# A change to a kernel

A Trainium2 kernel in raw Bass. Each change is traced through the code before it is run; then its result is given, and at the end why.

## The inputs

The reference program's inputs, by name, type and shape:

~~~text
x: float32 [8, 256, 512]
ctx_2048: float32 [8, 256, 512]
L0_xattn_Wq: float32 [512, 512]
L0_xattn_Wk: float32 [128, 512]
L0_xattn_Wv: float32 [128, 512]
L0_xattn_Wfc: float32 [512, 512]
L0_xattn_bfc: float32 [512]
L0_ffn_gate_w: float32 [32, 512]
L0_ffn_Wg: float32 [32, 512, 192]
L0_ffn_Wu: float32 [32, 512, 192]
L0_ffn_Wd: float32 [32, 192, 512]
L0_ffn_cWg: float32 [16, 512, 128]
L0_ffn_cWu: float32 [16, 512, 128]
L0_ffn_cWd: float32 [16, 128, 512]
~~~

## The kernel

This version passes the check below. Parts that the changes do not touch are left out, as marked.

~~~python
from contextlib import ExitStack
import concourse.bass as bass
from concourse import mybir
ALU = mybir.AluOpType
ACT = mybir.ActivationFunctionType
AX = mybir.AxisListType
F32 = mybir.dt.float32
I32 = mybir.dt.int32
U32 = mybir.dt.uint32
BF16 = mybir.dt.bfloat16
F16 = mybir.dt.float16
P = 128
D = 512
C = D // P
NB, S = 8, 256
TT = S // P
NT = NB * TT
H, G, DH = 32, 8, 16
J = H // 2
EPS = 1e-5
DMA = 16
ROWS_QK = 6 * DH
# ... lines 23 to 29 stand in the diff
STP = 3
VW = 2 * DH
def attention(nc, x_in, ctx_in, wq, wk, wv, wfc, bfc, xs, st_new, ident):
    with ExitStack() as ctx:
        sb = lambda n, s, d: ctx.enter_context(nc.sbuf_tensor(n, s, d))
        ps = lambda n, s: ctx.enter_context(nc.psum_tensor(n, s, F32))
        sem = lambda n: ctx.enter_context(nc.semaphore(n))
        Wq, Wfc = sb("Wq", [P, C, D], F32), sb("Wfc", [P, C, D], F32)
        Wk, Wv = sb("Wk", [P, C, P], F32), sb("Wv", [P, C, P], F32)
        Bfc = sb("Bfc", [P, D], F32)
        ctxT = [sb(f"ctxT{i}", [P, C, S], F32) for i in range(2)]
        st6 = sb("st6", [P, NT, 6], F32)
        mv = sb("mv", [P, NT, 2], F32)
        eps = sb("eps", [P, 1], F32)
# ... lines 44 to 47 left out
        q3 = [sb(f"q3{i}", [P, 3, C * S], BF16) for i in range(2)]
        k3 = [sb(f"k3{i}", [P, 3, S], BF16) for i in range(2)]
# ... lines 50 to 52 left out
        qst = [sb(f"qst{i}", [P, H, S], BF16) for i in range(2)]
        kst = [sb(f"kst{i}", [P, G, S], BF16) for i in range(2)]
        mx = [sb(f"mx{i}", [P, P], F32) for i in range(2)]
        nm = [sb(f"nm{i}", [4 * CH, 2, P], BF16) for i in range(2)]
# ... lines 57 to 66 left out
        w_loaded, passed = sem("a_loaded"), sem("passed")
        wk_loaded, wv_loaded, wq_loaded = sem("wk_loaded"), sem("wv_loaded"), sem("wq_loaded")
        GROUPS = tuple(zip(X_BEGINS, X_BEGINS[1:] + (NT,)))
        x_loaded = [sem(f"x_loaded{n}") for n in range(len(GROUPS))]
# ... lines 71 to 77 left out
        xt_empty, qp_empty, k_empty, v_empty = sem("xt_empty"), sem("qp_empty"), sem("k_empty"), sem("v_empty")
        mt_step, mt_empty = sem("mt_step"), sem("mt_empty")
        ov_empty, ovt_empty, ot_empty, fc_empty = sem("ov_empty"), sem("ovt_empty"), sem("ot_empty"), sem("fc_empty")
        rec_done = sem("rec_done")
        q_hi, q_mid, q_lo = sem("q_hi"), sem("q_mid"), sem("q_lo")
        k_hi, k_mid, k_lo = sem("k_hi"), sem("k_mid"), sem("k_lo")
        q_stacked, k_stacked = sem("q_stacked"), sem("k_stacked")
        q0_full, q0_hi, q0_empty, q0_mid, q0_lo = sem("q0_full"), sem("q0_hi"), sem("q0_empty"), sem("q0_mid"), sem("q0_lo")
        q0_stacked = [sem(f"q0_stacked{c}") for c in range(C)]
        s1_ready, max_done = sem("s1_ready"), sem("max_done")
        m_ready = [sem(f"m_ready{i}") for i in range(2)]
        st_ready, exp_done, av_done = sem("st_ready"), sem("exp_done"), sem("av_done")
        q0_ps = [stp[0][:, 0, :], stp[1][:, 0, :], stp[2][:, 0, :], ov[:, 0, :]]
        x0_ps = [s1[t][:, :, :].rearrange("p t s -> p (t s)") for t in range(TT)]
        def q_parts(b, n):
            return [q3[b % 2][:, l, n * 512:(n + 1) * 512] for l in range(3)]
        def q_counts(b, n):
            return (b - 1) * 2 + n
        def q0_parts(c):
            return [q3[0][:, l, c * S:(c + 1) * S] for l in range(3)]
# ... lines 98 to 110 stand in the diff
            def load_ctx(b):
                sp.dma_start(ctxT[b % 2][:, :, :], ctx_in[b]).then_inc(c_loaded[b % 2], DMA)
            load_x(0)
            load_ctx(0)
            sp.dma_start(Wk[:, :, :], wk).then_inc(wk_loaded, DMA)
            sp.dma_start(Wq[:, :, :], wq).then_inc(wq_loaded, DMA)
# ... lines 117 to 144 stand in the diff
                    load_ctx(b)
            def stack_max(n):
                b, c = n // NC, n % NC
                sp.wait_ge(mt_empty, n + 1)
                for l in range(2):
# ... lines 150 to 174 stand in the diff
            pool.wait_ge(ident_ready, 1)
            pool.affine_select(out=ident[:, :], in_=ident[:, :], compare_op=ALU.not_equal, fill=1.0, base=0,
                               pattern=[[-1, P]], channel_multiplier=1).then_inc(ident_ready, 1)
            for i in range(2):
                m = pool.memset(vx[i][:, :, :, DH:VW], 1.0)
            m.then_inc(vx_ready, 1)
            pool.wait_ge(vx_ready, 1)
            for i in range(2):
                m = pool.memset(kst[i][ROWS_QK:P, :, :], 1.0)
            m.then_inc(kst_ready, 1)
            pool.wait_ge(kst_ready, 1)
            def add_bias(b):
                for t in range(TT):
                    tile = b * TT + t
                    pool.wait_ge(xn_ready, tile + 1)
                    pool.tensor_tensor(xs[:, tile, :], xs[:, tile, :], Bfc[:, :], ALU.add).then_inc(xb_ready, 1)
# ... lines 191 to 194 left out
            def q_third(b, n):
                pool.wait_ge(q_mid, q_counts(b, n) + 1)
                pool.tensor_tensor(q_parts(b, n)[2], qres[n][:, :], q_parts(b, n)[1], ALU.subtract).then_inc(q_lo, 1)
            def k_third(b):
                pool.wait_ge(k_mid, b + 1)
                pool.tensor_tensor(k3[b % 2][:, 2, :], kres[:, :], k3[b % 2][:, 1, :], ALU.subtract).then_inc(k_lo, 1)
            k_third(0)
            for c in range(C):
                q0_third(c)
            k_third(1)
            q_third(1, 0)
            q_third(1, 1)
            pool.wait_ge(w_loaded, 2 * DMA)
            for b in range(NB):
# ... lines 209 to 216 stand in the diff
                ts = slice(b * TT, b * TT + TT)
                act.wait_ge(var_ready, b + 1)
# ... lines 219 to 224 stand in the diff
            def x_evac(b, t):
                act.wait_ge(xt_full, b * TT + t + 1)
                act.copy(xnT[:, :, t * P:(t + 1) * P], turn_cols).then_inc(xt_empty, 1)
            def k_first(b):
                act.wait_ge(k_full, b + 1)
                if b >= 2:
                    act.wait_ge(k_stacked, (b - 1) * 6 * DMA)
                act.copy(k3[b % 2][:, 0, :], turn[:, 0:S]).then_inc(k_hi, 1)
            def v_evac(b):
                act.wait_ge(v_full, b + 1)
                if b >= 2:
                    act.wait_ge(av_done, (b - 1) * G)
                act.copy(vx[b % 2][:, :, :, 0:DH], side[:, 0:S].rearrange("p (t g d) -> p t g d", t=TT, g=G))\
# ... lines 238 to 241 left out
            def q_first(b, n):
                if n == 0 and b == 2:
                    for c in range(C):
                        act.wait_ge(q0_stacked[c], 6 * DMA)
                elif n == 0 and b > 2:
                    act.wait_ge(q_stacked, (b - 2) * 6 * DMA)
                act.wait_ge(qp_full, q_counts(b, n) + 1)
                act.copy(q_parts(b, n)[0], side[:, :]).then_inc(q_hi, 1)
# ... lines 250 to 255 left out
            def o_evac(b, t):
                act.wait_ge(ot_full, b * TT + t + 1)
                if b:
                    act.wait_ge(fc_full, (b - 1) * TT + t + 1)
                act.copy(oT[t][:, :, :], turn_cols).then_inc(ot_empty, 1)
            def exponentials(b, j):
# ... lines 262 to 264 left out
                for r in range(2):
                    n = b * H + 2 * j + r
                    act.wait_ge(st_ready, n + 1)
                    act.activation(pt[g % 2][:, 2 * (j % 2) + r, :, :], stp[n % STP][:, :, :], ACT.Exp,
                                   scale=DH ** -0.5).then_inc(exp_done, 1)
            act.preload_act_table_set("natural_log_exp_and_others")
            deviations(0)
            k_first(0)
            x0_evac(0)
            x0_evac(1)
            for c in range(C):
                q0_first(c)
            v_evac(0)
            deviations(1)
# ... lines 279 to 312 stand in the diff
        @block.vector
        def _(dve):
            dve.memset(eps[:, :], EPS)
            for i in range(2):
                m = dve.memset(mx[i][:, :], 0.0)
            m.then_inc(mx_clear, 1)
            def moments(b):
                if b * TT in X_BEGINS:
                    dve.wait_ge(x_loaded[X_BEGINS.index(b * TT)], DMA)
                for t in range(b * TT, b * TT + TT):
                    dve.bn_stats(st6[:, t, :], xs[:, t, :]).then_inc(stats, 1)
                for t in range(b * TT, b * TT + TT):
                    dve.wait_ge(stats, t + 1)
                    m = dve.bn_aggr(mv[:, t, :], st6[:, t, :])
                m.then_inc(var_ready, 1)
            def refine(b):
                ts = slice(b * TT, b * TT + TT)
                dve.wait_ge(root_ready, b + 1)
                dve.scalar_tensor_tensor(fix[:, 0, ts], mv[:, ts, 1], EPS, root[:, ts], ALU.add,
                                         ALU.mult).then_inc(fixed, 1)
                dve.wait_ge(fixed, 2 * b + 1)
                dve.scalar_tensor_tensor(fix[:, 1, ts], fix[:, 0, ts], -0.5, root[:, ts], ALU.mult,
                                         ALU.mult).then_inc(fixed, 1)
                dve.wait_ge(fixed, 2 * b + 2)
                dve.scalar_tensor_tensor(rstd[:, ts], fix[:, 1, ts], 1.5, root[:, ts], ALU.add,
                                         ALU.mult).then_inc(rstd_ready, 1)
                dve.wait_ge(rstd_ready, b + 1)
            def normalise(b, t):
                tile = b * TT + t
                if tile >= 2:
                    dve.wait_ge(xt_full, tile - 1)
                dve.tensor_scalar(xn[:, t, :], xs[:, tile, :], mv[:, tile, 0:1], rstd[:, tile:tile + 1],
                                  ALU.subtract, ALU.mult).then_inc(xn_ready, 1)
            def k_split(b):
                dve.wait_ge(k_hi, b + 1)
                if b:
                    dve.wait_ge(k_lo, b)
                dve.tensor_tensor(kres[:, :], turn[:, 0:S], k3[b % 2][:, 0, :], ALU.subtract).then_inc(k_empty, 1)
                dve.wait_ge(k_empty, b + 1)
                dve.tensor_copy(k3[b % 2][:, 1, :], kres[:, :]).then_inc(k_mid, 1)
# ... lines 353 to 358 left out
            def q_split(b, n):
                dve.wait_ge(q_hi, q_counts(b, n) + 1)
                if b == 1:
                    dve.wait_ge(q0_lo, 2 * n + 2)
                else:
                    dve.wait_ge(q_lo, q_counts(b, n) - 1)
                dve.tensor_tensor(qres[n][:, :], side[:, :], q_parts(b, n)[0], ALU.subtract).then_inc(qp_empty, 1)
                dve.wait_ge(qp_empty, q_counts(b, n) + 1)
                dve.tensor_copy(q_parts(b, n)[1], qres[n][:, :]).then_inc(q_mid, 1)
            def row_max(b, j):
                for r in range(2):
                    h = 2 * (j % CH) + r
                    dve.wait_ge(s1_ready, b * H + 2 * j + r + 1)
                    dve.tensor_reduce(mx[j // CH % 2][:, h:2 * G:G], s1[r][:, :, :], AX.X, ALU.max)\
                       .then_inc(max_done, 1)
            def split_max(n):
                dve.wait_ge(mt_full, n + 1)
                if n >= 2:
                    dve.wait_ge(m_ready[n % 2], n // 2 * 4 * DMA)
                dve.tensor_scalar(nm[n % 2][:, 0, :], turn[0:4 * CH, 0:P], -1.0, None, ALU.mult).then_inc(mt_step, 1)
                dve.wait_ge(mt_step, n + 1)
                dve.scalar_tensor_tensor(nm[n % 2][:, 1, :], turn[0:4 * CH, 0:P], -1.0, nm[n % 2][:, 0, :],
                                         ALU.mult, ALU.subtract).then_inc(mt_empty, 1)
            def weigh(b, p):
                pair = b * C + p
                dve.wait_ge(ovt_full, pair + 1)
                if p == 0 and b >= 2:
                    dve.wait_ge(ot_full, (b - 1) * TT)
                v = turn[:, :].rearrange("p (k e) -> p k e", e=VW)
                dve.reciprocal(rec[pair % 2][:, :, :], v[:, :, DH:DH + 1]).then_inc(rec_done, 1)
                dve.wait_ge(rec_done, pair + 1)
                dst = o[b % 2][:, :, :].rearrange("p t (g c d) -> p t g c d", c=C, d=DH)[:, :, :, p, :]
                dve.tensor_tensor(dst, v[:, :, 0:DH].rearrange("p (t k) d -> p t k d", t=TT),
                                  rec[pair % 2][:, :, :].rearrange("p (t k) d -> p t k d", t=TT)
                                  .broadcast_to([P, TT, 2 * C, DH]), ALU.mult).then_inc(ovt_empty, 1)
            def add_out(b, t):
                tile = b * TT + t
                dve.wait_ge(xb_ready, tile + 1)
                dve.wait_ge(fc_full, tile + 1)
                dve.tensor_tensor(xs[:, tile, :], side[:, :], xs[:, tile, :], ALU.add).then_inc(fc_empty, 1)
                dve.wait_ge(fc_empty, tile + 1)
                dve.bn_stats(st_new[:, tile, :], xs[:, tile, :])
            moments(0)
            refine(0)
            normalise(0, 0)
            normalise(0, 1)
# ... lines 405 to 425 stand in the diff
            for b in range(NB):
# ... lines 427 to 433 stand in the diff
                    if j == 4 and b < NB - 3:
# ... lines 435 to 454 stand in the diff
            add_out(NB - 1, 0)
            add_out(NB - 1, 1)
        @block.tensor
        def _(pe):
            def transpose_x0(t):
                pe.wait_ge(xn_ready, t + 1)
                for c in range(C):
                    m = pe.transpose(x0_ps[t][:, c * P:(c + 1) * P], xn[:, t, c * P:(c + 1) * P], ident[:, :])
                m.then_inc(xt_full, 1)
            def transpose_x(b, t):
                pe.wait_ge(xn_ready, b * TT + t + 1)
                for c in range(C):
                    m = pe.transpose(turn[:, c * P:(c + 1) * P], xn[:, t, c * P:(c + 1) * P], ident[:, :])
                m.then_inc(xt_full, 1)
# ... lines 469 to 472 left out
            def project_q(b, n, parts):
                if 0 in parts:
                    pe.wait_ge(xt_empty, b * TT + TT)
                for i in parts:
                    k, c = i // C, i % C
                    m = pe.matmul(side[:, k * S:(k + 1) * S], Wq[:, c, (2 * n + k) * P:(2 * n + k + 1) * P],
                                  xnT[:, c, :], start=(c == 0), stop=(c == C - 1))
                if 2 * C - 1 in parts:
                    m.then_inc(qp_full, 1)
            def project_k(b):
                pe.wait_ge(c_loaded[b % 2], (b // 2 + 1) * DMA)
                for c in range(C):
                    m = pe.matmul(turn[:, 0:S], Wk[:, c, :], ctxT[b % 2][:, c, :], start=(c == 0), stop=(c == C - 1))
                m.then_inc(k_full, 1)
# ... lines 487 to 492 left out
            def scores_for_max(b, j):
                if j == 0:
                    pe.wait_ge(k_stacked, b * 6 * DMA + 6 * DMA)
                if b == 0 and j % CH == 0:
                    pe.wait_ge(q0_stacked[j // CH], 6 * DMA)
                elif j == 0:
                    pe.wait_ge(q_stacked, b * 6 * DMA)
                for r in range(2):
                    n = b * H + 2 * j + r
                    if n >= 2:
                        pe.wait_ge(max_done, n - 1)
                    for t in range(TT):
                        m = pe.matmul(s1[r][:, t, :], qst[b % 2][0:ROWS_QK, head(j, r), t * P:(t + 1) * P],
                                      kst[b % 2][0:ROWS_QK, head(j, r) // C, :], start=True, stop=True)
                    m.then_inc(s1_ready, 1)
            def scores(b, j):
                if j % CH == 0:
                    n = b * NC + j // CH
                    pe.wait_ge(m_ready[n % 2], (n // 2 + 1) * 4 * DMA)
                for r in range(2):
                    n = b * H + 2 * j + r
                    if n >= STP:
                        pe.wait_ge(exp_done, n + 1 - STP)
                    for t in range(TT):
                        m = pe.matmul(stp[n % STP][:, t, :], kst[b % 2][0:ROWS_ST, head(j, r) // C, t * P:(t + 1) * P],
                                      qst[b % 2][0:ROWS_ST, head(j, r), :], start=True, stop=True)
                    m.then_inc(st_ready, 1)
            def values(b, g):
# ... lines 521 to 527 left out
                pe.wait_ge(exp_done, b * H + 4 * g + 4)
# ... lines 529 to 533 left out
            def transpose_max(n):
                pe.wait_ge(max_done, (n + 1) * 2 * CH)
                pe.transpose(turn[:, 0:P], mx[n % 2][:, :], ident[:, :]).then_inc(mt_full, 1)
            def transpose_values(b, p):
                pair = b * C + p
                pe.wait_ge(ov_empty, pair + 1)
                for t in range(TT):
                    for i in range(2):
                        m = pe.transpose(turn[:, (2 * t + i) * P:(2 * t + i + 1) * P],
                                         xo[pair % 2][:, i, t * P:(t + 1) * P], ident[:, :])
                m.then_inc(ovt_full, 1)
            def transpose_o(b, t):
                for c in range(C):
                    m = pe.transpose(turn[:, c * P:(c + 1) * P], o[b % 2][:, t, c * P:(c + 1) * P], ident[:, :])
                m.then_inc(ot_full, 1)
            def project_out(b, t, cs):
                for c in cs:
                    if c == 0:
                        pe.wait_ge(ot_empty, b * TT + t + 1)
                    m = pe.matmul(side[:, :], oT[t][:, c, :], Wfc[:, c, :], start=(c == 0), stop=(c == C - 1))
# ... lines 554 to 575 stand in the diff
                        else:
# ... lines 577 to 588 stand in the diff
                            pe.wait_ge(xt_empty, (b + 2) * TT + TT)
                        else:
                            pe.wait_ge(mt_empty, b * NC + 2)
                        transpose_values(b - 1, 3)
                    if b < NB - 2:
                        pe.wait_ge(v_empty, b + 2)
                        project_q(b + 2, 0, (0, 1))
# ... lines 596 to 607 stand in the diff
                        pe.wait_ge(qp_empty, q_counts(b + 2, 0) + 1)
                    elif b < NB - 1:
                        pe.wait_ge(v_empty, b + 2)
# ... lines 611 to 617 stand in the diff
                        pe.wait_ge(mt_empty, 3)
# ... lines 619 to 660 stand in the diff
            pe.wait_ge(wk_loaded, DMA)
            project_k(0)
            transpose_x0(0)
            transpose_x0(1)
            pe.wait_ge(wq_loaded, DMA)
            pe.wait_ge(xt_empty, TT)
            for k in range(C):
                project_q0(k)
# ... lines 669 to 705 stand in the diff
                    elif j and j % 2 == 0:
                        values(b, j // 2 - 1)
            values(NB - 1, G - 1)
            pe.wait_ge(ovt_empty, NB * C - 1)
            transpose_values(NB - 1, 3)
            pe.wait_ge(ovt_empty, NB * C)
            transpose_o(NB - 1, 0)
            pe.wait_ge(fc_empty, (NB - 1) * TT)
            project_out(NB - 1, 0, range(C))
            pe.wait_ge(ot_empty, NB * TT - 1)
            transpose_o(NB - 1, 1)
            pe.wait_ge(fc_empty, NB * TT - 1)
            project_out(NB - 1, 1, range(C))
# ... lines 719 to 725 left out
NW = 4
# ... lines 727 to 733 left out
def route(nc, gate_w, xs, st6, ident, xd, out, tabs, wts, W, w_loaded):
    tok, dst, slot_e, slot_buf, cum_i, turns = tabs
    with ExitStack() as ctx:
        sb = lambda n, s, d: ctx.enter_context(nc.sbuf_tensor(n, s, d))
        ps = lambda n, s: ctx.enter_context(nc.psum_tensor(n, s, F32))
        sem = lambda n: ctx.enter_context(nc.semaphore(n))
# ... lines 740 to 793 left out
        xt_full, xt_empty, lgT_full, lgT_ready, lg_full = (
# ... lines 795 to 800 left out
        def _(sp):
# ... lines 802 to 807 left out
            sp.dma_start(out[0:NT * P, :].rearrange("(t p) d -> p t d", p=P), xs[:, :, :]).then_inc(out_ready, DMA)
            sp.wait_ge(zeros_ready, 1)
            sp.dma_start(out[NT * P:(NT + 1) * P, :], zeros[:, :]).then_inc(out_ready, DMA)
            for p in range(NW):
                load_expert(sp, wts, W, w_loaded, 0, p)
# ... lines 813 to 847 left out
        def _(act):
            act.wait_ge(var_ready, 1)
            act.activation(std[:, :], mv[:, :, 1], ACT.Sqrt, bias=eps[:, :]).then_inc(std_ready, 1)
            with act.Fori(0, NT // 2) as i:
                for p in range(2):
                    t = i * 2 + p
                    act.wait_ge(xt_full, t + 1 + NX)
                    act.copy(xnT[p][:, :, :], xt_ps[p][:, :].rearrange("p (c t) -> p c t", c=C)).then_inc(xt_empty, 1)
# ... lines 856 to 865 left out
        def _(pe):
# ... lines 867 to 869 left out
            def transpose(t, p):
                pe.wait_ge(xn_ready, t + 1)
                if not (isinstance(t, int) and t < 2):
                    pe.wait_ge(xt_empty, t - 1)
# ... lines 874 to 876 left out
            def logits(t, p):
                pe.wait_ge(xt_empty, t + 1)
# ... lines 879 to 923 left out
        def _(dve):
# ... lines 925 to 937 left out
            def normalise(t, p):
                dve.wait_ge(xt_full, t + 1)
                dve.wait_ge(xn_stored[p], (t - p) * (DMA // NX) + DMA)
                dve.tensor_scalar(xn[p][:, :], xs[:, bass.ds(t, 1), :].rearrange("p a d -> p (a d)"),
                                  mv[:, bass.ds(t, 1), 0], rstd[:, bass.ds(t, 1)], ALU.subtract,
                                  ALU.mult).then_inc(xn_ready, 1)
# ... lines 944 to 947 left out
            for p in range(NX - 1):
                normalise(p, p)
            with dve.Fori(0, NT // NX - 1) as i:
                for p in range(NX):
                    normalise(i * NX + p + NX - 1, (p + NX - 1) % NX)
                    logits_evac(i * NX + p, p % 2)
            normalise(NT - 1, NX - 1)
# ... lines 955 to 1031 left out
            done(dve.tensor_scalar(dst[:, :], far[:, :], 1.0, None, ALU.subtract))
def experts(nc, ident, xd, out, tabs, wts, W, w_loaded):
    tok, dst, slot_e, slot_buf, cum_i, turns = tabs
    with ExitStack() as ctx:
        sb = lambda n, s, d: ctx.enter_context(nc.sbuf_tensor(n, s, d))
        ps = lambda n, s: ctx.enter_context(nc.psum_tensor(n, s, F32))
        sem = lambda n: ctx.enter_context(nc.semaphore(n))
# ... lines 1039 to 1052 left out
        idx_ready, x_loaded = sem("idx_ready"), [sem(f"xg_loaded{i}") for i in range(2)]
        xt_full, xt_empty, gu_full = sem("xt_full2"), sem("xt_empty2"), sem("gu_full")
# ... lines 1055 to 1060 left out
        def _(sp):
            def arrived(i, p):
                sp.wait_ge(w_loaded[p], i * DMA + DMA)
# ... lines 1064 to 1066 left out
            with sp.Fori(1, E_ // NW) as i:
                for p in range(NW):
                    last = sp.value_load(cum_i[0:1, bass.ds(i * NW + p - NW, 1)], min_val=1, max_val=NS)
                    sp.wait_ge(slots_done, last)
                    load_expert(sp, wts, W, w_loaded, i, p)
# ... lines 1072 to 1077 left out
        def _(pool):
            def gather(s, p):
# ... lines 1080 to 1085 left out
                pool.indirect_dma_start(xg[p][:, :], None, xd[:, :], bass.IndirectOffsetOnAxis(idx[p][:, :], 0))\
                    .then_inc(x_loaded[p], DMA)
            def add(s, p):
                pool.tensor_copy(yidx[p][:, :], dst[:, bass.ds(s, 1)]).then_inc(yi_ready, 1)
# ... lines 1090 to 1109 left out
            for p in range(2):
                pool.wait_ge(x_loaded[p], n * DMA + DMA)
        @block.scalar
        def _(act):
            def x_evac(s, p):
                act.wait_ge(xt_full, s + 1)
                act.copy(xT[p][:, :, :], xt_ps[p][:, :].rearrange("p (c t) -> p c t", c=C)).then_inc(xt_empty, 1)
# ... lines 1117 to 1125 left out
            def slot(s, p, first=False):
                silu(s, p)
                x_evac(s + 1, 1 - p)
                if not first:
                    y_evac(s - 1, 1 - p)
            x_evac(0, 0)
# ... lines 1132 to 1140 left out
        def _(dve):
# ... lines 1142 to 1144 left out
            def weights_of(s, p):
                e = dve.value_load(slot_e[0:1, bass.ds(s, 1)], min_val=0, max_val=E_ - 1)
                dve.wait_ge(x_loaded[p], (s - p) * (DMA // 2) + DMA)
# ... lines 1148 to 1169 left out
        def _(pe):
            def transpose_x(s, p):
                pe.wait_ge(x_loaded[p], (s - p) * (DMA // 2) + DMA)
                for c in range(C):
                    m = pe.transpose(xt_ps[p][:, c * P:(c + 1) * P], xg[p][:, c * P:(c + 1) * P], ident[:, :])
                m.then_inc(xt_full, 1)
            def gate_up(s, p, buf):
                pe.wait_ge(xt_empty, s + 1)
# ... lines 1178 to 1218 left out
def build(nc, t, out):
    xd = nc.dram_tensor("xd", (NT * P, XW), F32, kind="Internal").ap()
    with ExitStack() as ctx:
        sb = lambda n, s, d: ctx.enter_context(nc.sbuf_tensor(n, s, d))
        xs, ident = sb("xs", [P, NT, D], F32), sb("ident", [P, P], F32)
        st_new = sb("st_new", [P, NT, 6], F32)
        tabs = (sb("tok", [P, NS + 2], U32), sb("dst", [P, NS], U32), sb("slot_e", [P, NS + 2], I32),
                sb("slot_buf", [P, NS + 2], I32), sb("cum_i", [P, E_], I32), sb("turns", [P, 2], I32))
        w_loaded = [ctx.enter_context(nc.semaphore(f"w_loaded{i}")) for i in range(NW)]
        attention(nc, t["x"], t["ctx"], t["wq"], t["wk"], t["wv"], t["wfc"], t["bfc"], xs, st_new, ident)
        W = sb("W", [P, NW, WW], F32)
        route(nc, t["gate_w"], xs, st_new, ident, xd, out, tabs, t["wts"], W, w_loaded)
        experts(nc, ident, xd, out, tabs, t["wts"], W, w_loaded)
def kernel(**inputs):
# ... lines 1233 to 1236 left out
    order = np.arange(D).reshape(G, C, DH).transpose(1, 2, 0).reshape(-1)
    order_k = np.arange(P).reshape(G, DH).T.reshape(-1)
# ... lines 1239 to 1246 left out
    arrays = {
# ... lines 1248 to 1252 left out
        "wfc": rows_in(a["L0_xattn_Wfc"].T),
        "bfc": np.broadcast_to(a["L0_xattn_bfc"], (P, D)),
# ... lines 1255 to 1264 left out
~~~

## The check

Each version is built for the chip and then run in the instruction-level simulator with its race detector on. The run must end, and the outputs must be finite and agree with the reference within bounds. A version can fail by a data race, a semaphore race, a deadlock, NaN or inf, wrong values, a read of memory that it has not written, or a refusal by the build. The simulator fills memory that was never written with NaN and refuses most reads of bytes that still belong to an earlier tile.

## Change 1, to the kernel above

~~~diff
--- before.py
+++ after.py
@@ -23,7 +23,7 @@
 ROWS_ST = ROWS_QK + 2
 ROWS_OF_Q = ((0, 16, 32), (48, 64), (80,))
 ROWS_OF_K = ((0, 48, 80), (16, 64), (32,))
-X_BEGINS = (0, 2, 4, 10)
+X_BEGINS = (0, 2, 4, 6)
 LEAD = 8
 CH = 4
 NC = J // CH
@@ -98,13 +98,16 @@
         def head(j, r):
             return (2 * (j % CH) + r) * C + j // CH
         def maxima_of(b, j):
-            return b + (j + LEAD) // J, (j + LEAD) % J
+            if b == 0 and j < LEAD - CH:
+                return [(0, CH + 2 * j), (0, CH + 2 * j + 1)]
+            at = b * J + j + LEAD
+            return [(at // J, at % J)] if at < NB * J else []
         def chunk_at(b, j):
-            return (b * J + j + LEAD) // CH - 1
+            return b * NC + j // CH + 1
         block = ctx.enter_context(nc.Block())
+        xv = x_in.rearrange("(t p) d -> p t d", p=P)
         @block.sync
         def _(sp):
-            xv = x_in.rearrange("(t p) d -> p t d", p=P)
             def load_x(k):
                 t0, t1 = GROUPS[k]
                 sp.dma_start(xs[:, t0:t1, :], xv[:, t0:t1, :]).then_inc(x_loaded[k], DMA)
@@ -117,28 +120,19 @@
             sp.dma_start(Wv[:, :, :], wv).then_inc(wv_loaded, DMA)
             load_x(1)
             load_ctx(1)
-            def stack_k(b):
-                if b >= 2:
-                    sp.wait_ge(st_ready, (b - 1) * H)
+            load_x(2)
+            def stack_k0():
                 for n, ready in ((0, k_hi), (1, k_mid), (2, k_lo)):
-                    sp.wait_ge(ready, b + 1)
+                    sp.wait_ge(ready, 1)
                     for at in ROWS_OF_K[n]:
-                        dst = kst[b % 2][at:at + DH, :, :].rearrange("p g t -> p (g t)")
-                        sp.dma_start(dst, k3[b % 2][:, n, :]).then_inc(k_stacked, DMA)
+                        dst = kst[0][at:at + DH, :, :].rearrange("p g t -> p (g t)")
+                        sp.dma_start(dst, k3[0][:, n, :]).then_inc(k_stacked, DMA)
             def stack_q0(c):
                 for n, ready in ((0, q0_hi), (1, q0_mid), (2, q0_lo)):
                     sp.wait_ge(ready, c + 1)
                     for at in ROWS_OF_Q[n]:
                         dst = qst[0][at:at + DH, c::C, :]
                         sp.dma_start(dst, q0_parts(c)[n]).then_inc(q0_stacked[c], DMA)
-            def stack_q(b):
-                if b >= 2:
-                    sp.wait_ge(st_ready, (b - 1) * H)
-                for n, ready in ((0, q_hi), (1, q_mid), (2, q_lo)):
-                    sp.wait_ge(ready, q_counts(b, 1) + 1)
-                    for at in ROWS_OF_Q[n]:
-                        dst = qst[b % 2][at:at + DH, :, :].rearrange("p h t -> p (h t)")
-                        sp.dma_start(dst, q3[b % 2][:, n, :]).then_inc(q_stacked, DMA)
             def next_ctx(b):
                 if b < NB:
                     sp.wait_ge(v_full, b - 1)
@@ -150,25 +144,16 @@
                     for t in range(TT):
                         dst = qst[b % 2][ROWS_QK + l:ROWS_QK + l + 1, c::C, t * P:(t + 1) * P]
                         sp.dma_start(dst, nm[n % 2][t * G:(t + 1) * G, l, :]).then_inc(m_ready[n % 2], DMA)
-            stack_k(0)
-            stack_q0(0)
-            load_x(2)
-            for c in range(1, C):
+            stack_k0()
+            for c in range(C):
                 stack_q0(c)
-            sp.dma_start(Wfc[:, :, :], wfc).then_inc(w_loaded, DMA)
-            sp.dma_start(Bfc[:, :], bfc).then_inc(w_loaded, DMA)
-            load_x(3)
             stack_max(0)
-            stack_k(1)
-            stack_q(1)
             for b in range(NB):
-                if 0 < b < NB - 1:
-                    stack_k(b + 1)
-                    stack_q(b + 1)
-                next_ctx(b + 2)
                 for j in range(0, J, CH):
                     if chunk_at(b, j) < NB * NC:
                         stack_max(chunk_at(b, j))
+                    if j == CH:
+                        next_ctx(b + 2)
         @block.gpsimd
         def _(pool):
             pool.memset(ident[:, :], 0.0).then_inc(ident_ready, 1)
@@ -209,8 +194,8 @@
                 add_bias(b)
                 if b < NB - 2:
                     q_third(b + 2, 0)
+                    k_third(b + 2)
                     q_third(b + 2, 1)
-                    k_third(b + 2)
         @block.scalar
         def _(act):
             def deviations(b):
@@ -219,6 +204,18 @@
                 act.activation(lnv[:, ts], mv[:, ts, 1], ACT.Ln, bias=eps[:, :]).then_inc(ln_ready, 1)
                 act.wait_ge(ln_ready, b + 1)
                 act.activation(root[:, ts], lnv[:, ts], ACT.Exp, scale=-0.5).then_inc(root_ready, 1)
+            def stack_q(b, n):
+                if n == 0:
+                    act.wait_ge(st_ready, (b - 1) * H)
+                act.wait_ge((q_hi, q_mid, q_lo)[n], q_counts(b, 1) + 1)
+                for at in ROWS_OF_Q[n]:
+                    dst = qst[b % 2][at:at + DH, :, :].rearrange("p h t -> p (h t)")
+                    act.dma_start(dst, q3[b % 2][:, n, :]).then_inc(q_stacked, DMA)
+            def stack_k(b, n):
+                act.wait_ge((k_hi, k_mid, k_lo)[n], b + 1)
+                for at in ROWS_OF_K[n]:
+                    dst = kst[b % 2][at:at + DH, :, :].rearrange("p g t -> p (g t)")
+                    act.dma_start(dst, k3[b % 2][:, n, :]).then_inc(k_stacked, DMA)
             def x0_evac(t):
                 act.wait_ge(xt_full, t + 1)
                 act.copy(xnT[:, :, t * P:(t + 1) * P], x0_ps[t].rearrange("p (c t) -> p c t", c=C)).then_inc(xt_empty, 1)
@@ -279,34 +276,43 @@
             k_first(1)
             x_evac(1, 0)
             x_evac(1, 1)
+            act.dma_start(xs[:, X_BEGINS[3]:NT, :], xv[:, X_BEGINS[3]:NT, :]).then_inc(x_loaded[3], DMA)
+            act.dma_start(Wfc[:, :, :], wfc).then_inc(w_loaded, DMA)
+            act.dma_start(Bfc[:, :], bfc).then_inc(w_loaded, DMA)
             q_first(1, 0)
-            q_first(1, 1)
             deviations(2)
             for b in range(NB):
                 for j in range(J):
                     exponentials(b, j)
+                    if b == 0 and j == 0:
+                        q_first(1, 1)
+                    if b == 0 and j in (1, 2, 3):
+                        stack_k(1, j - 1)
+                        stack_q(1, j - 1)
+                    if 0 < b < NB - 1 and j < 3:
+                        stack_q(b + 1, j)
+                    if 0 < b < NB - 1 and 3 <= j < 6:
+                        stack_k(b + 1, j - 3)
+                    if j == 0 and b < NB - 2:
+                        x_evac(b + 2, 0)
                     if j == 1 and b:
                         ov_evac(b - 1, 3)
-                    if j == 1 and b < NB - 2:
-                        x_evac(b + 2, 0)
                     if j == 2 and b < NB - 2:
                         x_evac(b + 2, 1)
                     if j == 2 and b < NB - 1:
                         v_evac(b + 1)
-                    if j == 5 and b:
-                        o_evac(b - 1, 0)
                     if j == 5 and b < NB - 2:
                         q_first(b + 2, 0)
                     if j in (5, 9, 13):
                         ov_evac(b, j // 4 - 1)
-                    if j == 6 and b:
-                        o_evac(b - 1, 1)
-                    if j == 6 and b < NB - 3:
+                    if j in (6, 7) and b:
+                        o_evac(b - 1, j - 6)
+                    if j == 8 and b < NB - 3:
                         deviations(b + 3)
                     if j == 12 and b < NB - 2:
+                        k_first(b + 2)
+                    if j == 13 and b < NB - 2:
                         q_first(b + 2, 1)
-                    if j == 13 and b < NB - 2:
-                        k_first(b + 2)
             ov_evac(NB - 1, 3)
             o_evac(NB - 1, 0)
             o_evac(NB - 1, 1)
@@ -405,21 +411,18 @@
             k_split(0)
             for c in range(C):
                 q0_split(c)
+            row_max(0, 0)
             moments(1)
             refine(1)
             normalise(1, 0)
             normalise(1, 1)
-            for j in range(LEAD):
-                if j == 1:
-                    k_split(1)
-                if j == 4:
-                    split_max(0)
-                    q_split(1, 0)
-                if j == 5:
-                    moments(2)
-                if j == 7:
-                    q_split(1, 1)
-                row_max(0, j)
+            row_max(0, 1)
+            k_split(1)
+            row_max(0, 2)
+            row_max(0, 3)
+            split_max(0)
+            moments(2)
+            q_split(1, 0)
             refine(2)
             normalise(2, 0)
             normalise(2, 1)
@@ -427,7 +430,11 @@
                 for j in range(J):
                     if j == 0 and b >= 2:
                         add_out(b - 2, 1)
-                    if j % CH == 0 and chunk_at(b, j) < NB * NC:
+                    if b == 0 and j == 1:
+                        q_split(1, 1)
+                    if j == 13 and b < NB - 2:
+                        k_split(b + 2)
+                    if j % CH == (2 if b == 0 and j < CH else 1) and chunk_at(b, j) < NB * NC:
                         split_max(chunk_at(b, j))
                     if j == 3 and b:
                         weigh(b - 1, 3)
@@ -435,20 +442,21 @@
                         moments(b + 3)
                     if j == 6 and b < NB - 2:
                         q_split(b + 2, 0)
-                    if j in (7, 11, 15):
-                        weigh(b, j // 4 - 1)
-                    if j == 8 and b < NB - 3:
-                        refine(b + 3)
-                    if j in (8, 9) and b < NB - 3:
-                        normalise(b + 3, j - 8)
+                    if j == 8:
+                        weigh(b, 0)
                     if j == 10 and b:
                         add_out(b - 1, 0)
-                    if j == 13 and b < NB - 2:
+                    if j == 10:
+                        weigh(b, 1)
+                    if j == 11 and b < NB - 3:
+                        refine(b + 3)
+                    if j in (11, 12) and b < NB - 3:
+                        normalise(b + 3, j - 11)
+                    if j == 14 and b < NB - 2:
                         q_split(b + 2, 1)
-                    if j == 14 and b < NB - 2:
-                        k_split(b + 2)
-                    b1, j1 = maxima_of(b, j)
-                    if b1 < NB:
+                    if j == 14:
+                        weigh(b, 2)
+                    for b1, j1 in maxima_of(b, j):
                         row_max(b1, j1)
             add_out(NB - 2, 1)
             weigh(NB - 1, 3)
@@ -554,22 +562,16 @@
                 if C - 1 in cs:
                     m.then_inc(fc_full, 1)
             def side_items(b, j):
-                if j % CH == 0 and chunk_at(b, j) < NB * NC:
-                    if j == 0 and b:
+                if b == 0 and j == 0:
+                    pe.wait_ge(qp_empty, 1)
+                    project_q(1, 1, range(2 * C))
+                if j == 0 and b < NB - 2:
+                    if b:
                         pe.wait_ge(ovt_empty, b * C - 1)
-                    elif j == 0:
-                        pe.wait_ge(xt_empty, 2 * TT)
-                    elif j == 4 and b:
-                        pe.wait_ge(ovt_empty, b * C)
-                    elif j == 4:
-                        pe.wait_ge(xt_empty, 3 * TT)
                     else:
-                        pe.wait_ge(ovt_empty, b * C + j // 4 - 1)
-                    transpose_max(chunk_at(b, j))
+                        pe.wait_ge(mt_empty, 1)
+                    transpose_x(b + 2, 0)
                 if j == 1:
-                    if b < NB - 2:
-                        pe.wait_ge(mt_empty, b * NC + 2)
-                        transpose_x(b + 2, 0)
                     if b < NB - 1:
                         if b >= 2:
                             pe.wait_ge(fc_empty, (b - 1) * TT)
@@ -577,12 +579,24 @@
                             pe.wait_ge(qp_empty, q_counts(b + 1, 1) + 1)
                         pe.wait_ge(c_loaded[(b + 1) % 2], ((b + 1) // 2 + 1) * DMA)
                         project_v(b + 1, 0)
+                    if b:
+                        if b < NB - 2:
+                            pe.wait_ge(xt_empty, (b + 2) * TT + 1)
+                        else:
+                            pe.wait_ge(ovt_empty, b * C - 1)
+                        transpose_max(chunk_at(b, j))
                 if j == 2:
                     if b < NB - 2:
-                        pe.wait_ge(xt_empty, (b + 2) * TT + 1)
+                        if b:
+                            pe.wait_ge(mt_empty, b * NC + 2)
+                        else:
+                            pe.wait_ge(xt_empty, 2 * TT + 1)
                         transpose_x(b + 2, 1)
                     if b < NB - 1:
                         project_v(b + 1, 1)
+                    if b == 0:
+                        pe.wait_ge(xt_empty, 3 * TT)
+                        transpose_max(chunk_at(0, j))
                 if j == 3:
                     if b:
                         if b < NB - 2:
@@ -596,12 +610,17 @@
                 if j == 4 and b < NB - 2:
                     project_q(b + 2, 0, (2, 3, 4))
                 if j == 5:
-                    if b:
-                        pe.wait_ge(mt_empty, b * NC + 3)
-                        transpose_o(b - 1, 0)
                     if b < NB - 2:
                         project_q(b + 2, 0, (5, 6, 7))
+                    if b:
+                        pe.wait_ge(ovt_empty, b * C)
+                    else:
+                        pe.wait_ge(mt_empty, 2)
+                    transpose_max(chunk_at(b, j))
                 if j == 6 and b:
+                    pe.wait_ge(mt_empty, b * NC + 3)
+                    transpose_o(b - 1, 0)
+                if j == 7 and b:
                     pe.wait_ge(ot_empty, (b - 1) * TT + 1)
                     transpose_o(b - 1, 1)
                     if b < NB - 2:
@@ -611,7 +630,7 @@
                     else:
                         pe.wait_ge(fc_empty, (b - 1) * TT)
                     project_out(b - 1, 0, (0,))
-                if j == 7:
+                if j == 8:
                     if b:
                         pe.wait_ge(ot_empty, b * TT)
                     else:
@@ -619,42 +638,46 @@
                     transpose_values(b, 0)
                     if b:
                         project_out(b - 1, 0, (1,))
-                if j == 8 and b:
-                    project_out(b - 1, 0, (2,))
-                if j == 9 and b:
-                    project_out(b - 1, 0, (3,))
-                if j == 10 and b < NB - 2:
+                if j == 9:
+                    if b:
+                        project_out(b - 1, 0, (2, 3))
+                    pe.wait_ge(ovt_empty, b * C + 1)
+                    transpose_max(chunk_at(b, j))
+                if j == 10:
+                    pe.wait_ge(mt_empty, b * NC + 4)
+                    transpose_values(b, 1)
+                if j == 11 and b < NB - 2:
                     if b:
                         pe.wait_ge(fc_empty, (b - 1) * TT + 1)
                     else:
                         pe.wait_ge(qp_empty, q_counts(b + 2, 0) + 1)
                     project_q(b + 2, 1, (0, 1, 2))
-                if j == 11:
-                    pe.wait_ge(mt_empty, b * NC + 4)
-                    transpose_values(b, 1)
+                if j == 12 and b < NB - 2:
+                    pe.wait_ge(ovt_empty, b * C + 2)
+                    project_k(b + 2)
+                if j == 13:
                     if b < NB - 2:
-                        project_q(b + 2, 1, (3, 4))
-                if j == 12 and b < NB - 2:
-                    project_q(b + 2, 1, (5, 6, 7))
-                if j == 13 and b < NB - 2:
-                    pe.wait_ge(mt_empty, b * NC + 5)
-                    project_k(b + 2)
+                        project_q(b + 2, 1, (3, 4, 5, 6, 7))
+                    if b < NB - 1:
+                        if b < NB - 2:
+                            pe.wait_ge(k_empty, b + 3)
+                        else:
+                            pe.wait_ge(ovt_empty, b * C + 2)
+                        transpose_max(chunk_at(b, j))
+                if j == 14:
+                    if b < NB - 1:
+                        pe.wait_ge(mt_empty, b * NC + 5)
+                    else:
+                        pe.wait_ge(ovt_empty, b * C + 2)
+                    transpose_values(b, 2)
                 if j == 14 and b:
                     if b < NB - 2:
                         pe.wait_ge(qp_empty, q_counts(b + 2, 1) + 1)
                     else:
                         pe.wait_ge(fc_empty, (b - 1) * TT + 1)
-                    project_out(b - 1, 1, (0, 1))
-                if j == 15:
-                    if b < NB - 2:
-                        pe.wait_ge(k_empty, b + 3)
-                    elif b < NB - 1:
-                        pe.wait_ge(mt_empty, b * NC + 5)
-                    else:
-                        pe.wait_ge(ovt_empty, b * C + 2)
-                    transpose_values(b, 2)
-                    if b:
-                        project_out(b - 1, 1, (2, 3))
+                    project_out(b - 1, 1, (0,))
+                if j == 15 and b:
+                    project_out(b - 1, 1, (1, 2, 3))
             pe.wait_ge(ident_ready, 2)
             for _ in range(20):
                 pe.transpose(turn[:, 0:P], ident[:, :], ident[:, :])
@@ -669,37 +692,29 @@
             pe.wait_ge(wv_loaded, DMA)
             project_v(0, 0)
             project_v(0, 1)
-            pe.wait_ge(k_empty, 1)
-            project_k(1)
             pe.wait_ge(mx_clear, 1)
-            for j in range(LEAD):
+            for j in range(CH):
                 scores_for_max(0, j)
                 if j == 0:
+                    pe.wait_ge(k_empty, 1)
+                    project_k(1)
+                if j == 1:
                     pe.wait_ge(k_empty, 2)
                     transpose_x(1, 0)
-                if j == 1:
+                if j == 2:
                     pe.wait_ge(xt_empty, TT + 1)
                     transpose_x(1, 1)
-                if j == 2:
                     pe.wait_ge(v_empty, 1)
                     project_q(1, 0, range(C))
-                if j == 3:
-                    project_q(1, 0, range(C, 2 * C))
-                    pe.wait_ge(xt_empty, 2 * TT)
-                    transpose_max(0)
-                if j == 5:
-                    pe.wait_ge(qp_empty, 1)
-                    project_q(1, 1, range(C))
-                if j == 6:
-                    project_q(1, 1, range(C, 2 * C))
+            project_q(1, 0, range(C, 2 * C))
+            transpose_max(0)
             pe.wait_ge(kst_ready, 1)
             pe.wait_ge(w_loaded, 2 * DMA)
             for b in range(NB):
                 for j in range(J):
                     scores(b, j)
                     side_items(b, j)
-                    b1, j1 = maxima_of(b, j)
-                    if b1 < NB:
+                    for b1, j1 in maxima_of(b, j):
                         scores_for_max(b1, j1)
                     if j == 0 and b:
                         values(b - 1, G - 1)
~~~

### Trace

1. The hunks, in order.
- `X_BEGINS` becomes (0,2,4,6), so the x groups are 0-2, 2-4, 4-6 and 6-16.
- `maxima_of` returns lists, `chunk_at` is now b*NC + j//CH + 1, and `xv` moves out of the sync block.
- SP: `load_x(2)` goes early. Stacking for b>=1, `load_x(3)`, Wfc and Bfc leave this queue. `next_ctx` follows the stack at j=4.
- Pool: `k_third(b+2)` goes between the two q thirds.
- Act: new `stack_q` and `stack_k` DMAs into qst/kst, the last x, Wfc and Bfc loads, and reordered evacuations.
- DVE: a prologue with four maxima, and `split_max`, `weigh`, `refine`, `k_split` moved.
- PE: new order of the users of `turn` and `side`, and a shorter prologue.

2. Are all x tiles loaded once and awaited? SP issues groups 0, 1, 2. Act issues `xs[:, X_BEGINS[3]:NT, :]`, tiles 6-15, on `x_loaded[3]`. `moments(3)` has 6 in X_BEGINS and waits `x_loaded[3]`; moments(4..7) follow it on DVE. `w_loaded` gets two increments of 16, and both Pool and PE wait for 32, the full count. Covered.

3. Do the maxima cover every pair once? The prologue does (0,0..3). For b=0, j=0..3 the list gives 4,5 / 6,7 / 8,9 / 10,11; j=4 gives at=12, j=8 gives (1,0). At b=7, j=7 at is 127; at j=8 it is 128 and the list is empty. PE and DVE iterate the same lists, so the `s1_ready` and `max_done` numbers agree.

4. Chunks of four. PE transposes chunk 0 in the prologue (`max_done` 8), chunk 1 at (0,2) (16, rows 4-7 done at j=1), chunk 2 at (0,5), 3 at (0,9), 4 at (0,13), then 5 at (1,1). DVE splits at j%4==1, and at 2 for b=0, j<4: the same places. Last ones: 29, 30, 31 at (7,1), (7,5), (7,9); 32 is guarded on both engines. Can `row_max` overwrite mx before PE reads it? row_max(0,8) writes mx[0] after split_max(0) waited for `mt_full`; row_max(0,12) writes mx[1] after split_max(1); row_max(1,0) at (0,8) follows split_max(2) at (0,5). Each is ordered.

5. Does any user of `turn` start before the previous reader ends? Prologue: k0, k1 after `k_empty` 1, x(1,0) after `k_empty` 2, x(1,1) after `xt_empty` 3, max 0 after `xt_empty` 4, the wait inside project_q(1,0). b=0: x(2,0) after `mt_empty` 1, x(2,1) after `xt_empty` 5, max 1 after 6, max 2 after `mt_empty` 2, values 0 after 3, max 3 after `ovt_empty` 1, values 1 after `mt_empty` 4, k(2) after `ovt_empty` 2, max 4 after `k_empty` 3, values 2 after `mt_empty` 5. b=1: x(3,0) after `ovt_empty` 3, max 5 after `xt_empty` 7, x(3,1) after `mt_empty` 6, values(0,3) after `xt_empty` 8, max 6 after `ovt_empty` 4, o after `mt_empty` 7, then `ot_empty` 1 and 2. b=6: max 25 after `ovt_empty` 23, max 28 after 26, values after `mt_empty` 29. b=7, j=14 has `ovt_empty` 30. The chain has no gap.

6. `side`: q(1,1) after `qp_empty` 1; v(1) at (0,1) after `qp_empty` 2; q(2,0) after `v_empty` 2; q(2,1) at j=11 after `qp_empty` 3; v(2) at (1,1) after `qp_empty` 4. For 1 <= b < NB - 2 project_out(b-1,0) runs at j=7-9, q(b+2,1) at 11-13 after `fc_empty` (b-1)*2+1, and project_out(b-1,1) at 14-15 after `qp_empty`. Is a group broken by another start in the bank? The Trainium skill's PSUM page says a first matmul clears the bits of its whole bank. Parts 0-2 then 3-7 leave, of the `side_items`, only project_k between them, in `turn`; the k=1 start falls after half 0 is summed. No group is lost.

7. xnT: x_evac(b+2,0) moved to j=0. It writes what project_q(b+1,1) reads. That projection is at (b-1,13), or at (0,0) before `transpose_x(2, 0)`. TensorE matmuls complete in program order, as the skill's TensorE page states, so `xt_full` proves the reads are over.

8. Act stacking. At (0,1) stack_q(1,0) needs `q_hi` 2; q_first(1,1) ran at (0,0). At (0,2) `q_mid` 2 comes from q_split(1,1) at DVE (0,1). At (0,3) `q_lo` 2 comes from Pool, whose prologue includes q_third(1,1). For b=1, stack_q(2,0) waits `st_ready` 32, so scores(0) are finished with qst[0]. `stack_k` has no `st_ready` wait: does it overwrite kst[0] under scores(0)? It runs at (1,3), after stack_q's wait at (1,0) on the same sequencer. For b+1=1, kst[1] has no earlier reader, and the Pool memset touches only rows 96 up. At b=6, q_first is absent and stack_q(7) and stack_k(7) still run; b=7 issues none. The wait of value 0 for b=1 is met at once.

9. Shared counts: can stack_k(1) increments satisfy the wait for stack_k(0)? PE waited 96 on `k_stacked` before scores_for_max(0,0), and act issues stack_k(1) only after exponentials(0,1), downstream of it. PE waits 192 at (0,8), and stack_k(2) starts at act (1,3). `q_stacked`: PE waits 96 at (0,8), stack_q(2) starts at (1,0). q_first(3,0) at (1,5) waits 96, already proven; the same holds for k_first. Completion counts do not mix.

10. Deadlock? PE scores(b,j) need exponentials(b,j-1), first half. Act items therefore may need PE side work up to j+1. x_evac at 0, 2; v at 2; q_first at 5, 13; o at 6, 7; k_first at 12: each PE producer has the same j. In the prologue DVE waits for deviations(2), which follows q_first(1,0); `moments(2)` precedes q_split(1,0), and PE gives `qp_full` before transpose_max(0). No ring there. At (0,0): project_q(1,1) needs q_split(1,0), already issued. At (b,13): project_q, then `k_empty`, needing act (b,12) and DVE's k_split before its split_max. At (b,14): DVE runs q_split before weigh, and PE issues the values transpose before its `qp_empty` wait. Pool's k_third, then q_third(.,1), follows DVE's j=13, 14 order. `refine` at 11 needs deviations at 8 and moments at 4.

11. SP: `next_ctx(3)` follows stack_max(6), fed at (1,5), and is needed by project_k(3) at (1,12). ctxT[1] was last read by v(1) at (0,2), and `v_full` 2 covers it. scores(0,4) need chunk 1, split at (0,2); scores(1,4) need chunk 5, split at (1,1). Enough lead.

12. Lines of `values`, `ov_evac` and the wait head of `exponentials` are left out; pair 0, 1, 2 values finish at j=4, 8, 12, before evacuations at 5, 9, 13 and transposes at 8, 10, 14. weigh(b,0) keeps its `ot_full` wait. New DMAs are HWDGE with equal dtypes on both sides, which is legal on the Activation queue.

13. Weighing: no fault was followed to an end. The riskiest new access is the act-issued kst overwrite without its own guard, closed by `act.wait_ge(st_ready, (b - 1) * H)` in the earlier stack_q. The forecast is a pass, with residual doubt about a missed cycle.

Verdict before the run: it passes the check (chance of passing: 84 in 100).

### Result

The version passed the check. It also gave the right result on a Trainium2 chip.

## Why change 1 passed

A near version deadlocked:

~~~text
DeadlockException: Deadlock detected!
simulate(): machine quiescent with 21 timeline(s) still parked — deadlock:
  core 0 I-128: parked on SemWait { wait: SyncWait { sync_type: semaphore, id: 140, ant_name: Some("mt_empty"), wait_mode: sem_ge_imm, wait_value: Some(5), wait_reg: None }, receive_overhead_ns: 0 }
  core 0 I-1607: parked on SemWait { wait: SyncWait { sync_type: semaphore, id: 131, ant_name: Some("mt_full"), wait_mode: sem_ge_imm, wait_value: Some(5), wait_reg: None }, receive_overhead_ns: 11 }
[cut]
~~~

From that version to this one:

~~~diff
--- before.py
+++ after.py
@@ -195,6 +195,6 @@
                 if b < NB - 2:
                     q_third(b + 2, 0)
+                    k_third(b + 2)
                     q_third(b + 2, 1)
-                    k_third(b + 2)
         @block.scalar
         def _(act):
@@ -433,4 +433,6 @@
                     if b == 0 and j == 1:
                         q_split(1, 1)
+                    if j == 13 and b < NB - 2:
+                        k_split(b + 2)
                     if j % CH == (2 if b == 0 and j < CH else 1) and chunk_at(b, j) < NB * NC:
                         split_max(chunk_at(b, j))
@@ -451,6 +453,4 @@
                     if j in (11, 12) and b < NB - 3:
                         normalise(b + 3, j - 11)
-                    if j == 13 and b < NB - 2:
-                        k_split(b + 2)
                     if j == 14 and b < NB - 2:
                         q_split(b + 2, 1)
~~~

The tightest new place is block step j = 13. After `project_k(b + 2)` fills `turn`, the tensor queue runs `pe.wait_ge(k_empty, b + 3)` before `transpose_max(chunk_at(b, j))`. At b = 0 that is `k_empty` 3, then chunk 4. Only `k_split(2)` raises `k_empty` to 3. In the passing version the vector queue runs `k_split(b + 2)` ahead of `split_max(chunk_at(b, j))`, so `turn` is read to form the residual and is freed, the transpose runs and `mt_full` reaches 5.

The near version ran `split_max` first. `split_max(4)` waits for `mt_full` 5, which the transpose behind `k_empty` 3 must give, while `k_split(2)` stands behind `split_max(4)` on the same queue. That is a ring on every schedule. The message fits: I-1607, parked on `mt_full` 5, is that wait; I-128, parked on `mt_empty` 5, is likely `stack_max(4)` on the sync queue, a victim. The wait on `k_empty` falls in the cut part, so it is inferred.

The deciding rule comes from the code: a wait blocks what follows on its queue. Moving `k_third` on Pool closes no ring, since in the near version `k_split(2)` still came before `q_split(2, 1)`; that move alone is not run.

The trace in hindsight. The forecast was right. Step 10 decided it: it states that `k_empty` needs "DVE's k_split before its split_max", exactly the order the near version broke. Recounted: chunk_at(0, 13) = 4, `k_empty` 3, `mt_full` 5. Step 13 named the kst overwrite as riskiest; its guard holds, but the near run points to the order in step 10. Step 12 left `values`, `ov_evac` and the head of `exponentials` open, and step 10 relied on the waits of `exponentials`. The simulator pass settles its "residual doubt about a missed cycle"; the chip's right result is separate evidence.

To carry over. When a shared PSUM buffer gets a new order of users on the tensor queue, check that the vector queue drains them in that same order, because a consumer that waits for the later user ahead of the earlier drain closes a ring.
